# A change to a kernel

A Trainium2 kernel in raw Bass. Each change is traced through the code before it is run; then its result is given, and at the end why.

## The reference

~~~python
import numpy as np
import jax
import jax.numpy as jnp
def _softmax(x, axis=-1):
    return jax.nn.softmax(x, axis=axis)
def _gelu(x):
    return jax.nn.gelu(x, approximate=True)
def _silu(x):
    return jax.nn.silu(x)
def _sigmoid(x):
    return jax.nn.sigmoid(x)
def _layernorm(x, axis=-1, eps=1e-05):
    m = jnp.mean(x, axis=axis, keepdims=True)
    v = jnp.var(x, axis=axis, keepdims=True)
    return (x - m) / jnp.sqrt(v + eps)
def _scatter_add(tgt, idx, src, axis=0):
    return tgt.at[idx].add(src)
def _segment_sum(src, seg, n):
    return jax.ops.segment_sum(src, seg, n)
kernel_name = 'mk_flamingo_gated_d1_seqx_r4_712323'
def setup_inputs(seed: int=0):
    np.random.seed(seed)
    _w = jnp.asarray
    def _rec_inputs():
        import jax
        import jax.numpy as jnp
        _rk = jax.random.key(seed)
        x = -0.000125 + 0.9999 * jax.random.normal(jax.random.fold_in(_rk, 1), (2, 1024, 256), jnp.float32)
        _lenS = 1024 - jax.random.randint(jax.random.fold_in(_rk, 7), (2,), 0, max(1, 1024 // 4) + 1, jnp.int32)
        _lenS2 = 77 - jax.random.randint(jax.random.fold_in(_rk, 8), (2,), 0, max(1, 77 // 4) + 1, jnp.int32)
        _ctx_1024P = jax.random.normal(jax.random.fold_in(_rk, 11), (2, 16, 256), jnp.float32)
        _ctx_1024c = jax.random.dirichlet(jax.random.fold_in(_rk, 511), 0.3 * jnp.ones((16,), jnp.float32), (2, 77))
        _ctx_1024t = jnp.einsum('bsk,bkd->bsd', _ctx_1024c, _ctx_1024P)
        _ctx_1024t = _ctx_1024t * jax.lax.rsqrt(jnp.mean(jnp.square(_ctx_1024t)) + 1e-12) * 0.953939
        ctx_1024 = -1.52775e-05 + 0.999936 * (_ctx_1024t + 0.3 * jax.random.normal(jax.random.fold_in(_rk, 611), (2, 77, 256), jnp.float32))
        _validS = jnp.arange(1024)[None, :] < _lenS[:, None]
        _validS2 = jnp.arange(77)[None, :] < _lenS2[:, None]
        _causal = jnp.tril(jnp.ones((1024, 1024), dtype=bool))
        mask_BxS2_bk0 = jnp.logical_not(jnp.broadcast_to(_validS2[:, :], (2, 77)))
        _g = jax.random.normal(jax.random.fold_in(_rk, 9001), (2, 1), jnp.float32)
        _g = jnp.sign(_g) * jnp.maximum(jnp.abs(_g), 1.0) + (_g == 0) * 1.0
        g_xattn = _g[0]
        g_ffn = _g[1]
        return (x, ctx_1024, mask_BxS2_bk0, g_xattn, g_ffn)
    x, ctx_1024, mask_BxS2_bk0, g_xattn, g_ffn = _rec_inputs()
    def _L0_xattn_setup():
        import jax, jax.numpy as jnp
        import numpy as np
        B, L1, L2, H = (16, 512, 512, 256)
        key = jax.random.key(seed)
        kx, ky, km, kw, kb = jax.random.split(key, 5)
        x = jax.random.normal(kx, (B, L1, H), dtype=jnp.float32)
        y = jax.random.normal(ky, (B, L2, H), dtype=jnp.float32)
        y_mask = jax.random.randint(km, (B, L2), 0, 8) == 0
        stdv = 1.0 / np.sqrt(H)
        W = jax.random.uniform(kw, (H, H), minval=-stdv, maxval=stdv, dtype=jnp.float32)
        b = jax.random.uniform(kb, (H,), minval=-stdv, maxval=stdv, dtype=jnp.float32)
        return {'x': x, 'y': y, 'y_mask': y_mask, 'W': W, 'b': b}
    _L0_xattn_all = _L0_xattn_setup()
    _L0_xattn_in = {k: v for k, v in _L0_xattn_all.items() if k in ('W', 'b')}
    del _L0_xattn_all
    def _L0_ffn_setup():
        import jax, jax.numpy as jnp
        import numpy as np
        E = 8
        TOPK = 2
        H = 256
        I = 256
        ISH = I * 2
        B, S = (2, 256)
        key = jax.random.key(seed)
        ks = jax.random.split(key, 7)
        s = 0.02
        return {'hidden_states': jax.random.normal(ks[0], (B, S, H), jnp.float32), 'w_router': jax.random.normal(ks[1], (H, E), jnp.float32) * s, 'fc1_w': jax.random.normal(ks[2], (E, H, 2 * I), jnp.float32) * s, 'fc2_w': jax.random.normal(ks[3], (E, I, H), jnp.float32) * s, 'gate_w': jax.random.normal(ks[4], (H, ISH), jnp.float32) * s, 'up_w': jax.random.normal(ks[5], (H, ISH), jnp.float32) * s, 'down_w': jax.random.normal(ks[6], (ISH, H), jnp.float32) * s}
    _L0_ffn_all = _L0_ffn_setup()
    _L0_ffn_in = {k: v for k, v in _L0_ffn_all.items() if k in ('w_router', 'fc1_w', 'fc2_w', 'gate_w', 'up_w', 'down_w')}
    del _L0_ffn_all
    return {'x': x, 'ctx_1024': ctx_1024, 'mask_BxS2_bk0': mask_BxS2_bk0, 'g_xattn': g_xattn, 'g_ffn': g_ffn, 'L0_xattn_W': _L0_xattn_in['W'], 'L0_xattn_b': _L0_xattn_in['b'], 'L0_ffn_w_router': _L0_ffn_in['w_router'], 'L0_ffn_fc1_w': _L0_ffn_in['fc1_w'], 'L0_ffn_fc2_w': _L0_ffn_in['fc2_w'], 'L0_ffn_gate_w': _L0_ffn_in['gate_w'], 'L0_ffn_up_w': _L0_ffn_in['up_w'], 'L0_ffn_down_w': _L0_ffn_in['down_w']}
def reference(x, ctx_1024, mask_BxS2_bk0, g_xattn, g_ffn, L0_xattn_W, L0_xattn_b, L0_ffn_w_router, L0_ffn_fc1_w, L0_ffn_fc2_w, L0_ffn_gate_w, L0_ffn_up_w, L0_ffn_down_w):
    import jax
    import jax.numpy as jnp
    def _L0_xattn_ref(x, y, y_mask, W, b):
        import jax, jax.numpy as jnp
        import numpy as np
        B, L1, L2, H = (16, 512, 512, 256)
        x_proj = jax.nn.relu(jnp.einsum('bih,oh->bio', x, W) + b)
        y_proj = jax.nn.relu(jnp.einsum('bjh,oh->bjo', y, W) + b)
        scores = jnp.einsum('bih,bjh->bij', x_proj, y_proj)
        scores = jnp.where(y_mask[:, None, :], -jnp.inf, scores)
        alpha = jax.nn.softmax(scores, axis=-1)
        matched_seq = jnp.einsum('bij,bjh->bih', alpha, y)
        return matched_seq
    def _L0_ffn_ref(hidden_states, w_router, fc1_w, fc2_w, gate_w, up_w, down_w):
        import jax, jax.numpy as jnp
        import numpy as np
        E = 8
        TOPK = 2
        H = 256
        I = 256
        ISH = I * 2
        B, S = (2, 256)
        orig_shape = hidden_states.shape
        x = hidden_states.reshape(-1, orig_shape[-1])
        logits = x @ w_router
        top_logits, top_idx = jax.lax.top_k(logits, TOPK)
        scores = jax.nn.softmax(top_logits, axis=-1)
        flat_idx = top_idx.reshape(-1)
        sorted_idx = jnp.argsort(flat_idx)
        permuted = x[sorted_idx // TOPK]
        eid = flat_idx[sorted_idx]
        out_perm = jnp.zeros((permuted.shape[0], orig_shape[-1]), x.dtype)
        for e in range(E):
            m = (eid == e).astype(x.dtype)[:, None]
            h1 = permuted * m @ fc1_w[e]
            proj, gate = jnp.split(h1, 2, axis=-1)
            out_perm = out_perm + jax.nn.silu(proj) * gate @ fc2_w[e]
        unperm = jnp.zeros_like(out_perm).at[sorted_idx].set(out_perm)
        moe_out = (unperm.reshape(-1, TOPK, orig_shape[-1]) * scores[:, :, None]).sum(axis=1)
        moe_out = moe_out.reshape(orig_shape)
        shared = jax.nn.silu(hidden_states @ gate_w) * (hidden_states @ up_w) @ down_w
        return moe_out + shared
    x = x + jnp.tanh(g_xattn[0]) * _L0_xattn_ref(_layernorm(x, axis=-1), ctx_1024, mask_BxS2_bk0, L0_xattn_W, L0_xattn_b)
    x = x + jnp.tanh(g_ffn[0]) * _L0_ffn_ref(_layernorm(x, axis=-1), L0_ffn_w_router, L0_ffn_fc1_w, L0_ffn_fc2_w, L0_ffn_gate_w, L0_ffn_up_w, L0_ffn_down_w)
    return x
_drawn_inputs = setup_inputs
def setup_inputs(seed=0):
    import zlib
    import numpy as np
    out = dict(_drawn_inputs(seed))
    spreads = {}
    factors = {'L0_ffn_w_router': 7.616,
     'L0_ffn_fc1_w': 6.574,
     'L0_ffn_fc2_w': 6.602,
     'L0_ffn_gate_w': 3.303,
     'L0_ffn_up_w': 3.307,
     'L0_ffn_down_w': 3.268}
    for name, (base, spread) in spreads.items():
        noise = np.random.default_rng([zlib.crc32(name.encode()), seed]).standard_normal(out[name].shape)
        drawn = base * np.exp(spread * noise) if base else spread * noise
        out[name] = jnp.asarray(drawn.astype(out[name].dtype))
    for name, factor in factors.items():
        out[name] = (out[name] * factor).astype(out[name].dtype)
    return out
~~~

## The kernel

This version passes the check below. Parts that the changes do not touch are left out, as marked.

~~~python
import concourse.bass as bass
from concourse import mybir
from contextlib import ExitStack
# ... lines 4 to 9 stand in the diff
ACT = mybir.ActivationFunctionType
X = mybir.AxisListType.X
P = 128
B, S, D = 2, 1024, 256
# ... lines 14 to 16 left out
TOK = B * S
NT = TOK // P
TB = S // P
NG = 8
GT = NT // NG
GN = GT * P
K = D // P
FC = F // P
NS = 4
SN = TOK // NS
ST = SN // P
UNITS = NS * FC
# ... lines 29 to 34 stand in the diff
EPS = 1e-5
SCH = 6
WCH = 3 * E
CHUNKS = SCH + WCH
SLOTS = 4
LOADS = 8
SMALL = 2 + K + K * E
NH = 2
HT = NT // NH
IN_A = 7
HELD = 2
U0 = UNITS - HELD
MID = tuple(IN_A + 2 * i for i in range(5))
LAST = tuple(range(CHUNKS - 3, CHUNKS))
# ... lines 49 to 55 stand in the diff
    parts_v = parts.rearrange("(k g p t) d -> k g p t d", k=2, g=NS, t=ST)
    with ExitStack() as ctx:
        here = [16640]
        def at_byte(name, shape, dt, byte):
            return nc.alloc_sbuf_tensor_at(name, shape, dt, offset=byte)
        def sb(name, shape, dt=F32):
# ... lines 62 to 68 stand in the diff
        def sem(name):
            return ctx.enter_context(nc.semaphore(name))
        ew_hi_at = here[0]
        ew_hi = sb("ew_hi", [P, WCH, 512], F32R)
        ew_lo_at = here[0]
        ew_lo = sb("ew_lo", [P, WCH, 512], F32R)
        sw_at = here[0]
        sw_hi = sb("sw_hi", [P, SCH, 512], F32R)
# ... lines 77 to 83 stand in the diff
        ht_lo = sb("ht_lo", [P, K, TOK], F32R)
        act = sb("act", [P, 2, 512])
        act_hi_at = here[0]
# ... lines 87 to 89 left out
        sw_raw = at_byte("sw_raw", [P, SCH, 512], F32, sw_at + SCH * 2048)
        ew_raw = at_byte("ew_raw", [P, WCH, 512], F32, ew_lo_at)
        a1 = ew_hi_at + 12 * 2048
        xn = [at_byte(f"xn{i}", [P, GT, D], F32, a1 + 2048 * i) for i in range(2)]
        xt_hi = [at_byte(f"xt_hi{i}", [P, K, GN], F32R, a1 + 4096 + 2048 * i) for i in range(2)]
        xt_lo = [at_byte(f"xt_lo{i}", [P, K, GN], F32R, act_lo_at + 2048 * i) for i in range(2)]
        xp = [at_byte(f"xp{i}", [P, K, GN], F32, a1 + 8192 + 2048 * i) for i in range(2)]
        wt = at_byte("wt", [P, K, D], F32, a1 + 12288)
        wt_hi = at_byte("wt_hi", [P, K, D], F32R, act_hi_at)
        wt_lo = at_byte("wt_lo", [P, K, D], F32R, act_hi_at + 2048)
# ... lines 100 to 119 left out
        m_xt_hi = at_byte("m_xt_hi", [P, 2, D], F32R, ht_hi_at)
        m_xt_lo = at_byte("m_xt_lo", [P, 2, D], F32R, ht_hi_at + 2048)
# ... lines 122 to 124 left out
        ident = sb("ident", [P, P])
        ones = sb("ones", [P, P], BF16)
        before = sb("before", [P, P], BF16)
# ... lines 128 to 144 left out
        nb2 = sb("nb2", [P, NT])
        s_max = sb("s_max", [P, NT])
        s_sum = sb("s_sum", [P, NT])
        s_inv = sb("s_inv", [P, NT])
# ... lines 149 to 165 left out
        t_exp = sb("t_exp", [P, N_TILES])
        t_expm = sb("t_expm", [P, N_TILES])
        t_w = sb("t_w", [P, N_TILES], I32)
        t_off = sb("t_off", [P, N_TILES], I32)
        t_offf = sb("t_offf", [P, N_TILES])
        dst_tmp = sb("dst_tmp", [P, N_TILES])
        dst = sb("dst", [P, N_TILES], I32)
        w_t = sb("w_t", [P, N_TILES])
        pad_rows = sb("pad_rows", [P, ROW])
        assert here[0] <= 229376, here[0]
        bank = [ctx.enter_context(nc.psum_tensor(f"bank{i}", [P, 512], F32)) for i in range(8)]
# ... lines 177 to 194 stand in the diff
        def after(eng, name, value):
            if not (isinstance(value, int) and value <= 0):
                eng.wait_ge(s[name], value)
# ... lines 198 to 201 left out
        def at(t3, i):
            return t3[:, bass.ds(i, 1), :].rearrange("p a d -> p (a d)")
# ... lines 204 to 221 left out
        def _(sp):
            def load_x(g):
                b, t = g // (NG // B), GT * (g % (NG // B))
                sp.dma_start(acc[:, GT * g:GT * g + GT, :], x_v[b, :, t:t + GT, :]).then_inc(x_in[g], 16)
            sp.dma_start(acc[0:P // 2, 0:GT, :], x_v[0, 0:P // 2, 0:GT, :]).then_inc(x_in[0], 16)
            load_x(1)
            sp.dma_start(sm[:], small).then_inc(small_in, 16)
            sp.dma_start(mrow[:], mask).then_inc(mask_in, 16)
            sp.wait_ge(x_in[0], 32)
            for g in range(2, NG):
                load_x(g)
            for i in range(0, CHUNKS, 2):
                c = ORDER[i]
# ... lines 235 to 253 stand in the diff
                     for p in range(SLOTS)]
                for p in range(SLOTS):
                    sp.wait_ge(part_out[p], n[p])
                for g in range(NS):
                    if g >= 2:
                        sp.wait_ge(landed[g - 2], 16)
                    sp.dma_start(buf[:, ST * g:ST * g + ST, :], parts_v[part, g])\
                        .then_inc(landed[g], 16)
            for g in range(NS - 1):
                after(sp, "done", g + 1)
                b, t = g // (NS // B), ST * (g % (NS // B))
                sp.dma_start(out_v[b, :, t:t + ST, :], acc[:, ST * g:ST * g + ST, :]).then_inc(s["outs"], 16)
            after(sp, "dn_added", TOK // P)
            sp.dma_start(out_v[B - 1, :, TB - 2:TB, :], acc[:, NT - 2:NT, :]).then_inc(s["outs"], 16)
            for p in range(SLOTS):
                sp.wait_ge(part_out[p], 16 * ((N_TILES + SLOTS - 1 - p) // SLOTS))
            after(sp, "outs", 16 * (NS + 1))
        @block.gpsimd
        def _(pool):
            pool.memset(ident[:], 0.0).then_inc(s["const_i"], 1)
            pool.memset(half[:], -0.5).then_inc(s["const_m"], 1)
            pool.wait_ge(s["const_i"], 1)
            pool.affine_select(out=ident[:], in_=ident[:], compare_op=ALU.not_equal, fill=1.0, base=0,
                               pattern=[[-1, P]], channel_multiplier=1).then_inc(s["const_i"], 1)
            pool.wait_ge(s["const_m"], 1)
            pre = {"1": 0, "2": 0}
            def rstd(which, sl, ve, mv, nm, rs):
                n = sl.stop - sl.start
                pool.tensor_scalar(ve[:, sl], mv[:, sl, 1], EPS, None, ALU.add).then_inc(s["pre" + which], 1)
                pool.tensor_scalar(nm[:, sl], mv[:, sl, 0], -1.0, None, ALU.mult).then_inc(s["pre" + which], 1)
# ... lines 284 to 289 left out
            def norm_first(g):
                after(pool, "rstd1", g + 1)
                after(pool, "xt_ps", g - 1)
                for j in range(GT):
                    i = GT * g + j
                    pool.tensor_scalar(xn[g % 2][:, j, :], acc[:, i, :], nm1[:, i:i + 1], rs1[:, i:i + 1],
                                       ALU.add, ALU.mult).then_inc(s["xn_ready"], 1)
            def rstd_second(g):
                pool.wait_ge(s["mean2"], g + 1)
                sl = slice(GT * g, GT * g + GT)
                rstd("2", sl, ve2, mv2, nm2, rs2).then_inc(s["pow2"], 1)
                pool.wait_ge(s["pow2"], g + 1)
                pool.tensor_tensor(out=nb2[:, sl], in0=nm2[:, sl], in1=rs2[:, sl], op=ALU.mult).then_inc(s["rstd2"], 1)
# ... lines 303 to 312 left out
            def constants():
                pool.wait_ge(s["const_c"], 1)
                pool.affine_select(out=before[:], in_=ones[:], compare_op=ALU.is_gt, fill=0.0, base=0,
                                   pattern=[[1, P]], channel_multiplier=-1).then_inc(s["const_c"], 1)
                for t_, step_, n_, base_, by_row in ((e_m8, 1, E, -E, 0), (e_reg, REGION, E, 0, 0),
                                                     (tix, 1, N_TILES, 0, 0), (e9, 1, E + 1, 0, 0),
# ... lines 319 to 325 stand in the diff
                pool.memset(pad_rows[:, D + 1:ROW], 0.0).then_inc(s["const_r"], 3)
            def weight_fields(h):
                sl = slice(HT * h, HT * h + HT)
                after(pool, "tg_half", 2)
                after(pool, "w_tanh", h + 1)
                pool.tensor_scalar(hrows[:, sl, D + 2], wsm[:, 3, sl], tgh[:, 0:1], tgh[:, 0:1], ALU.mult, ALU.add)\
                    .then_inc(s["fields"], 1)
                pool.tensor_scalar(hrows[:, sl, D + 3], wsm[:, 3, sl], tgh[:, 1:2], None, ALU.mult)\
# ... lines 334 to 349 stand in the diff
                if t + 2 < NG:
                    norm_first(t + 2)
                if 0 <= t - 2:
# ... lines 353 to 389 left out
        def _(a):
            a.dma_start(acc[P // 2:P, 0:GT, :], x_v[0, P // 2:P, 0:GT, :]).then_inc(x_in[0], 16)
# ... lines 392 to 394 left out
            def hi(out_, in_, name):
                return a.activation(out_, in_, ACT.Identity).then_inc(s[name], 1)
# ... lines 397 to 408 left out
            def cut_context():
                a.wait_ge(y_in, 16)
                after(a, "tanh_g", 1)
                a.activation(y_hi[:], y_raw[:], ACT.Identity, scale=tg[0:J, 0:1]).then_inc(s["y_h"], 1)
# ... lines 413 to 421 left out
            def project_relu(g):
                after(a, "sc_ps", g - 1)
                for o in range(K):
                    after(a, "xp_ps", K * g + o + 1)
                    a.activation(xp[g % 2][:, o, :], BP[o][:, 0:GN], ACT.Relu, bias=bcol[:, o:o + 1])\
                        .then_inc(s["xp"], 1)
            def softmax_exp(g):
                after(a, "sc_max", g + 1)
                for j in range(GT):
                    i = GT * g + j
                    a.activation(s_in[g % 2][:, j, :], s_in[g % 2][:, j, :], ACT.Exp, bias=s_max[:, i:i + 1],
                                 accum_out=s_sum[:, i:i + 1]).then_inc(s["sc_exp"], 1)
            def copy_eT(g):
                after(a, "eT_ps", g + 1)
                after(a, "mt_ps", g - 1)
                hi(eT_hi[g % 2][:], bank[3][0:J, 0:GN], "eT_h")
            def norm_second(g):
# ... lines 439 to 446 stand in the diff
            def silu(n):
                after(a, "gate_ps", n + 1)
                after(a, "act_l", n - 1)
                a.activation(act[:, n % 2, :], GU[n % 2][0][:], ACT.Silu).then_inc(s["sil"], 1)
            def silu_hi(n):
                after(a, "prod", n + 1)
                after(a, "dn_ps", n - 1)
                hi(act_hi[:, n % 2, :], act[:, n % 2, :], "act_h")
            def weight_tanh(h):
                sl = slice(HT * h, HT * h + HT)
# ... lines 457 to 462 left out
            for t in range(NG):
# ... lines 464 to 472 left out
                if t == 3:
                    norm_second(0)
                if 4 <= t < NG - 1:
# ... lines 476 to 481 stand in the diff
            norm_second(NG - 3)
            softmax_exp(NG - 1)
# ... lines 484 to 500 stand in the diff
                    weight_tanh(1)
                silu(n)
                more = 3 if n < 6 else 2
                for j in range(i, i + more):
                    cut_hi(j)
# ... lines 506 to 514 stand in the diff
                a.activation(act[:, p, 0:I], M_H[p][:, 0:I], ACT.Silu).then_inc(s["m_sil"], 1)
            def m_a(t, p):
                after(a, "aT_ps", t + 1)
                after(a, "y2_ps", t - 1)
                hi(act_hi[:, p, 0:I], M_A[:, 0:I], "aT_h")
            def m_y(t, p):
                after(a, "y2_ps", t + 1)
                after(a, "w_f", t + 1)
                if t >= SLOTS:
                    a.wait_ge(part_out[t % SLOTS], 16 * (t // SLOTS))
# ... lines 525 to 532 stand in the diff
            m_x(2, 0)
            m_silu(1, 1)
            after(a, "dn_ps", U0)
            m_a(0, 0)
            m_x(3, 1)
            for t in range(2, N_TILES):
                m_silu(t, t % 2)
                m_a(t - 1, 1 - t % 2)
                if t + 2 < N_TILES:
                    m_x(t + 2, t % 2)
                m_y(t - 2, t % 2)
            m_a(N_TILES - 1, (N_TILES - 1) % 2)
            for t in (N_TILES - 2, N_TILES - 1):
                m_y(t, t % 2)
            after(a, "aT_ps", N_TILES)
# ... lines 548 to 553 left out
            a.dma_start(out_v[B - 1, :, TB - ST:TB - 2, :], acc[:, NT - ST:NT - 2, :]).then_inc(s["outs"], 16)
        @block.vector
        def _(v):
            TT, TS, STT = v.tensor_tensor, v.tensor_scalar, v.scalar_tensor_tensor
            def lo(out_, in_, hi_, name):
                return TT(out_, in_, hi_.bitcast(F32), ALU.subtract).then_inc(s[name], 1)
            def stats_first(g):
                v.wait_ge(x_in[g], 16 if g else 32)
                for j in range(GT):
                    v.bn_stats(st1[:, GT * g + j, :], acc[:, GT * g + j, :]).then_inc(s["stats1"], 1)
# ... lines 564 to 567 left out
            def softmax_in(g):
                after(v, "sc_ps", g + 1)
                after(v, "eT_ps", g - 1)
                TT(s_in[g % 2][:], bank[2][:, 0:GT * J].rearrange("p (t j) -> p t j", t=GT),
                   bc_mid(mbias[:, batch_of(g), :], GT), ALU.add).then_inc(s["sc_in"], 1)
                after(v, "sc_in", g + 1)
                v.tensor_reduce(s_max[:, GT * g:GT * g + GT], s_in[g % 2][:], X, ALU.max, negate=True)\
                    .then_inc(s["sc_max"], 1)
            def softmax_out(g):
                sl = slice(GT * g, GT * g + GT)
                after(v, "sc_exp", GT * (g + 1))
                v.reciprocal(s_inv[:, sl], s_sum[:, sl]).then_inc(s["s_inv"], 1)
            def residual(g):
                after(v, "mt_ps", g + 1)
                after(v, "s_inv", g + 1)
                for j in range(GT):
                    i = GT * g + j
                    STT(out=acc[:, i, :], in0=bank[4][:, j * D:j * D + D], scalar=s_inv[:, i:i + 1], in1=acc[:, i, :],
                        op0=ALU.mult, op1=ALU.add).then_inc(s["resid"], 1)
            def stats_second(g):
                for j in range(GT):
                    after(v, "resid", GT * g + j + 1)
                    v.bn_stats(st2[:, GT * g + j, :], acc[:, GT * g + j, :]).then_inc(s["stats2"], 1)
                after(v, "stats2", GT * g + GT)
                for j in range(GT):
                    ins = v.bn_aggr(mv2[:, GT * g + j, :], st2[:, GT * g + j, :])
                ins.then_inc(s["mean2"], 1)
            def turn_x(g):
                after(v, "xt_h", g + 1)
                lo(xt_lo[g % 2][:].rearrange("p k n -> p (k n)"), bank[0][:],
                   xt_hi[g % 2][:].rearrange("p k n -> p (k n)"), "xt_l")
# ... lines 599 to 604 stand in the diff
                lo(ht_lo[:, :, sl], bank[5][:].rearrange("p (k n) -> p k n", k=K), ht_hi[:, :, sl], "ht_l")
            def product(n):
                after(v, "sil", n + 1)
                after(v, "up_ps", n + 1)
                if n // FC < NS - 1:
                    TT(act[:, n % 2, :], act[:, n % 2, :], GU[n % 2][1][:], ALU.mult).then_inc(s["prod"], 1)
                else:
                    STT(out=act[:, n % 2, :], in0=act[:, n % 2, :], scalar=tg[:, 1:2], in1=GU[n % 2][1][:],
                        op0=ALU.mult, op1=ALU.mult).then_inc(s["prod"], 1)
            def product_lo(n):
                after(v, "act_h", n + 1)
                after(v, "dn_ps", n - 1)
                lo(act_lo[:, n % 2, :], act[:, n % 2, :], act_hi[:, n % 2, :], "act_l")
            def add_down(g):
                after(v, "dn_ps", FC * g + FC if g < NS - 1 else 0)
                for j in range(ST):
                    i = ST * g + j
                    down_ = BD[g][j // 2][:, (j % 2) * D:(j % 2) * D + D]
                    if g < NS - 1:
                        STT(out=acc[:, i, :], in0=down_, scalar=tg[:, 1:2], in1=acc[:, i, :],
                            op0=ALU.mult, op1=ALU.add).then_inc(s["dn_added"], 1)
                    else:
                        after(v, "last_ps", j // 2 + 1)
                        TT(acc[:, i, :], acc[:, i, :], down_, ALU.add).then_inc(s["dn_added"], 1)
            v.wait_ge(x_in[0], 32)
            for j in range(GT):
                v.bn_stats(st1[:, j, :], acc[:, j, :]).then_inc(s["stats1"], 1)
# ... lines 632 to 634 left out
                TS(ve1[:, j:j + 1], mv1[:, j, 1:2], EPS, None, ALU.add).then_inc(s["var_first"], 1)
# ... lines 636 to 647 left out
            TS(mbias[:], mrow[:], -BIG, None, ALU.mult).then_inc(s["mask_b"], 1)
# ... lines 649 to 651 left out
            TS(tgh[:, 0:1], tg[:, 1:2], 0.5, None, ALU.mult).then_inc(s["tg_half"], 1)
            TS(tgh[:, 1:2], tg[:, 1:2], -1.0 / TOK, None, ALU.mult).then_inc(s["tg_half"], 1)
# ... lines 654 to 674 left out
            def second_choice(h):
# ... lines 676 to 678 left out
                TT(pick[:, sl, :], oh[:, 0], oh[:, 1], ALU.add).then_inc(s["picked"], 1)
            def weigh(h):
                sl = slice(HT * h, HT * h + HT)
                after(v, "picked", h + 1)
                TT(wsm[:, 0, sl], idx[:, 0, sl], idx[:, 1, sl], ALU.is_lt).then_inc(s["wts"], 1)
                TT(wsm[:, 1, sl], mx[:, 0, sl], mx[:, 1, sl], ALU.subtract).then_inc(s["wts"], 1)
                TT(hrows[:, sl, D + 1], idx[:, 0, sl], idx[:, 1, sl], ALU.min).then_inc(s["low_expert"], 1)
# ... lines 686 to 688 left out
            def slots(h, ps):
                after(v, "rank_ps", h + 1)
                rk = ps[:, 0:HT * E].rearrange("p (t e) -> p t e", e=E)
                TT(place[:], rk, bc_mid(e_reg[:], HT), ALU.add).then_inc(s["placed"], 1)
# ... lines 693 to 705 left out
            for t in range(1, NG):
# ... lines 707 to 713 left out
                if t == 1:
                    after(v, "y_h", 1)
                    STT(out=y_lo[:], in0=y_raw[:], scalar=tg[0:J, 0:1], in1=y_hi[:].bitcast(F32), op0=ALU.mult,
                        op1=ALU.subtract).then_inc(s["y_l"], 1)
# ... lines 718 to 729 left out
                if 3 <= t < NG - 1:
                    turn_x(t + 1)
                if t == 3:
# ... lines 733 to 738 stand in the diff
            residual(NG - 2)
# ... lines 740 to 746 stand in the diff
            residual(NG - 1)
            stats_second(NG - 1)
            product_lo(0)
# ... lines 750 to 763 stand in the diff
            cut_later(4)
            slots(1, bank[5])
            v.tensor_copy(cnt[:], bank[5][:, HT * E:(HT + 1) * E]).then_inc(s["tb"], 1)
            product_lo(4)
            product(5)
            add_down(0)
            cut_later(5)
            product_lo(5)
# ... lines 772 to 774 left out
            then(TS(cnti[:, 1, :], cnt[:], float(P - 1), None, ALU.add), "tb")
            then(TS(cnti[:, 2, :], cnti[:, 1, :], 7, None, ALU.arith_shift_right), "tb")
# ... lines 777 to 782 left out
            for k in range(2):
                TS(turns_f[:, k, :], down3[:], cum[:, 3, E - 2 + k:E - 1 + k], None, ALU.add).then_inc(s["tb"], 1)
# ... lines 785 to 789 left out
            TS(turns_n[:], turns_i[:], 2, 4, ALU.arith_shift_right, ALU.logical_shift_left).then_inc(s["tiles_known"], 1)
            then(TT(cmp9[:, :, 0:E], bc_mid(cum[:, 3, :], N_TILES), bc_last(tix[:], E), ALU.is_le), "tb")
            then(v.tensor_reduce(t_exp[:], cmp9[:, :, 0:E], X, ALU.add), "tb")
            TS(t_w[:], t_exp[:], float(E - 1), None, ALU.min).then_inc(s["tiles_known"], 1)
            TS(t_expm[:], t_exp[:], -float(E), None, ALU.add).then_inc(s["t_expm"], 1)
            then(TT(cum[:, 4, :], cum[:, 3, :], cum[:, 0, :], ALU.subtract), "tb")
            product(7)
            then(STT(out=cum[:, 2, :], in0=cum[:, 4, :], scalar=-float(P), in1=e_reg[:], op0=ALU.mult, op1=ALU.add), "tb")
            v.memset(cmp9b[:, :, E], float(PAD_ROW)).then_inc(s["tb"], 1)
            n["tb"] += 1
            then(STT(out=cmp9b[:, :, 0:E], in0=bc_last(tix[:], E), scalar=float(P), in1=bc_mid(cum[:, 2, :], N_TILES),
                     op0=ALU.mult, op1=ALU.add), "tb")
            product_lo(7)
            cut_later(7)
            then(TT(cmp9[:], bc_mid(e9[:], N_TILES), bc_last(t_exp[:], E + 1), ALU.is_equal), "tb")
            then(TT(cmp9b[:], cmp9b[:], cmp9[:], ALU.mult), "tb")
            then(v.tensor_reduce(t_offf[:], cmp9b[:], X, ALU.add), "tb")
            v.tensor_copy(t_off[:], t_offf[:]).then_inc(s["tiles_known"], 1)
            for u in range(8, U0 - 1):
                product(u)
                if u % FC == 1:
                    add_down(u // FC - 1)
# ... lines 812 to 829 stand in the diff
            def m_a(t, p):
# ... lines 831 to 838 stand in the diff
            m_x(2, 0)
            add_down(NS - 2)
            m_prod(1, 1)
# ... lines 842 to 845 left out
            for t in range(2, N_TILES):
                m_prod(t, t % 2)
                m_a(t - 1, 1 - t % 2)
                if t + 2 < N_TILES:
                    m_x(t + 2, t % 2)
                    m_dst(t + 2)
            m_a(N_TILES - 1, (N_TILES - 1) % 2)
            def add_low(g):
# ... lines 854 to 856 left out
                TT(acc[:, sl, :], acc[:, sl, :], low_buf[:, sl, :], ALU.add).then_inc(s["low_added"], 1)
            def add_high(g):
# ... lines 859 to 861 left out
                TT(acc[:, sl, :], acc[:, sl, :], high_buf[:, sl, :], ALU.add).then_inc(s["done"], 1)
# ... lines 863 to 877 left out
        def _(pe):
# ... lines 879 to 897 left out
            def turn_x(g):
# ... lines 899 to 906 left out
                ins.then_inc(s["xt_ps"], 1)
            def project(g):
# ... lines 909 to 911 left out
                for i, (w_, x_) in enumerate(((wt_hi, xt_hi), (wt_lo, xt_hi), (wt_hi, xt_lo))):
                    if i == 2:
                        after(pe, "xt_l", g + 1)
                    for o in range(K):
# ... lines 916 to 918 left out
                        if i == 2:
                            ins.then_inc(s["xp_ps"], 1)
            def scores(g):
# ... lines 922 to 929 left out
                ins.then_inc(s["sc_ps"], 1)
            def turn_e(g):
# ... lines 932 to 935 left out
                ins.then_inc(s["eT_ps"], 1)
            def matched(g):
                after(pe, "y_l", 1)
                after(pe, "eT_l", g + 1)
                after(pe, "resid", GT * g)
                b = batch_of(g)
                for j in range(GT):
                    ins = mm3(bank[4][:, j * D:j * D + D],
                              lambda k: both(eT_hi[g % 2], eT_lo[g % 2], full_, slice(j * P, j * P + P)),
                              lambda k: both(y_hi, y_lo, full_, b, full_), 1)
                ins.then_inc(s["mt_ps"], 1)
            def turn_h(g):
                after(pe, "h_ready", GT * (g + 1))
                after(pe, "yp_r", K)
                after(pe, "ht_l", g)
# ... lines 951 to 957 stand in the diff
                for j in range(GT):
                    i = GT * g + j
                    at_ = i * 2 * E
                    for k in range(K):
                        pe.matmul(bank[6][:, at_:at_ + 2 * E], ht_hi[:, k, i * P:(i + 1) * P], wr[:, k, :],
                                  start=k == 0, stop=False, skip_group_check=True)
                        ins = pe.matmul(bank[6][:, at_:at_ + E], ht_lo[:, k, i * P:(i + 1) * P], wr[:, k, 0:E],
                                        start=False, stop=k == K - 1, skip_group_check=True)
                ins.then_inc(s["lg_ps"], 1)
            def rank_in_tile(h, ps):
                here_ = HT * h
                pe.matmul(ps[:, 0:HT * E], before[:], pick[:, here_:here_ + HT, :].rearrange("p t e -> p (t e)"),
                          start=True, stop=False, skip_group_check=True)
            def rank_past(h, ps, j):
                t0, t1 = max(0, j + 1 - HT * h), HT + 1 if h == NH - 1 else HT
# ... lines 973 to 980 left out
            def shared_in(ps, n, c, name):
                g, f = n // FC, n % FC
                mm3(ps[:], lambda k: both(sw_hi, sw_lo, full_, c + k, slice(f * P, f * P + P)),
                    lambda k: both(ht_hi, ht_lo, full_, k, slice(g * SN, (g + 1) * SN)), K).then_inc(s[name], 1)
# ... lines 985 to 1048 left out
            def add_high():
                pe.wait_ge(high_in[NS - 1], 16)
# ... lines 1051 to 1092 left out
            after(pe, "eT_l", NG)
# ... lines 1094 to 1099 left out
            after(pe, "resid", NT)
# ... lines 1101 to 1103 left out
            turn_h(NG - 1)
            down(1)
            router(NG - 1)
# ... lines 1107 to 1125 stand in the diff
                    lambda k: weights(e, k, 0, 512), K).then_inc(s["h1_ps"], 1)
            def m_turn_a(t, p):
                after(pe, "m_prod", t + 1)
                after(pe, "aT_l", t)
                for k in range(K):
                    ins = pe.transpose(M_A[:, k * P:(k + 1) * P], act[:, p, k * P:(k + 1) * P], ident[:])
                ins.then_inc(s["aT_ps"], 1)
            def m_down(t, p, e):
                after(pe, "aT_l", t + 1)
                after(pe, "y_sb", t - 1)
                mm3(M_Y[p][:, 0:D], lambda k: both(act_hi, act_lo, full_, p, slice(k * P, k * P + P)),
                    lambda k: weights(e, 2, k * D, k * D + D), K).then_inc(s["y2_ps"], 1)
            after(pe, "slots", NH)
# ... lines 1139 to 1168 stand in the diff
                    e.append(expert_of(t + 1))
                    m_up(t + 1, 1 - p, e[t + 1])
            m_turn_a(N_TILES - 1, (N_TILES - 1) % 2)
            for t in (N_TILES - 2, N_TILES - 1):
                m_down(t, t % 2, e[t])
            after(pe, "aT_l", N_TILES)
            gate_up(U0)
            after(pe, "m_prod", N_TILES)
            gate_up(U0 + 1)
            down(U0)
            down(U0 + 1)
# ... lines 1180 to 1212 left out
~~~

## The check

Each version is built for the chip and then run in the instruction-level simulator with its race detector on. The run must end, and the outputs must be finite and agree with the reference within bounds. A version can fail by a data race, a semaphore race, a deadlock, NaN or inf, wrong values, a read of memory that it has not written, or a refusal by the build. The simulator fills memory that was never written with NaN and refuses most reads of bytes that still belong to an earlier tile.

## Change 1, to the kernel above

~~~diff
--- before.py
+++ after.py
@@ -4,6 +4,7 @@
 F32 = mybir.dt.float32
 F32R = mybir.dt.float32r
 BF16 = mybir.dt.bfloat16
+F16 = mybir.dt.float16
 I32 = mybir.dt.int32
 U8 = mybir.dt.uint8
 ALU = mybir.AluOpType
@@ -29,6 +30,7 @@
 REGION = TOK + P
 PAD_ROW = E * REGION
 ROW = D + 4
+UP = 2048.0
 N_TILES = (2 * TOK + E * (P - 1)) // P
 NOWHERE = 1.0e6
 BIG = 1.0e30
@@ -49,7 +51,7 @@
 LATER = {3: 1, 4: 1, 5: 1, 6: 1, 7: 1, 8: 1, 9: 2, 10: 2, 11: 2, 12: 3}
 ORDER = list(range(SCH + 8)) + list(range(SCH + 12, CHUNKS)) + list(range(SCH + 8, SCH + 12))
 def build(nc, x, ctx_t, ctx_in, mask, small, W_t, chunks, out):
-    rows = nc.dram_tensor("rows", [PAD_ROW + P, ROW], F32).ap()
+    rows = nc.dram_tensor("rows", [PAD_ROW + P, 2 * ROW], F16).ap()
     parts = nc.dram_tensor("parts", [2 * TOK, D], F32).ap()
     x_v = x.rearrange("b (p t) d -> b p t d", t=TB)
     out_v = out.rearrange("b (p t) d -> b p t d", t=TB)
@@ -62,7 +64,7 @@
             n = 1
             for d in shape[1:]:
                 n *= d
-            n *= 2 if dt is BF16 else 1 if dt is U8 else 4
+            n *= 2 if dt in (BF16, F16) else 1 if dt is U8 else 4
             h = at_byte(name, shape, dt, here[0])
             here[0] += (n + 31) // 32 * 32
             return h
@@ -77,7 +79,9 @@
         sw_lo = sb("sw_lo", [P, SCH, 512], F32R)
         acc = sb("acc", [P, NT, D])
         hrows_at = here[0]
-        hrows = sb("hrows", [P, NT, ROW])
+        hrows = sb("hrows", [P, NT + GT, ROW])
+        xt16 = at_byte("xt16", [P, LOADS, 2 * K, P], F16, hrows_at)
+        xinfo = at_byte("xinfo", [P, LOADS, 4], F32, hrows_at + LOADS * 1024)
         ht_hi_at = here[0]
         ht_hi = sb("ht_hi", [P, K, TOK], F32R)
         ht_lo_at = here[0]
@@ -177,18 +181,19 @@
         GU = ((bank[0], bank[1]), (bank[2], bank[3]))
         BD = ((bank[4], bank[7]), (bank[5], bank[6]), (bank[4], bank[7]), (bank[5], bank[6]))
         BP = (bank[1], bank[7])
-        M_H, M_Y, M_A, M_X = (bank[2], bank[3]), (bank[4], bank[7]), bank[1], bank[0]
+        M_H, M_Y, M_A = (bank[2], bank[3]), (bank[4], bank[7]), bank[1]
         names = """const_i const_c const_r const_m stats1 mean1 mean_first var_first rstd_first pre1 rstd1 xn_first xn_ready yp_ps yp_r tanh_g tg_half mask_b wr_h wr_l
-            xt_ps xt_h xt_l wt_h wt_l y_h y_l xp_ps xp sc_ps sc_in sc_max sc_exp eT_ps eT_h eT_l mt_ps s_inv resid stats2 mean2 pre2 pow2 rstd2 h_ready
+            xt_ps xt_h xt_l wt_h wt_l y_h y_l xp_ps xp sc_ps sc_in sc_max sc_exp eT_ps eT_h eT_l mt_ps s_inv resid stats2 mean2 pre2 pow2 rstd2 h_ready h_hi h_lo
             hT_ps ht_h ht_l lg_ps lg_read rt picked rank_ps placed wts low_expert w_sign w_tanh fields slots t_expm scattered pads tb tiles_known
             chunk_h chunk_lp chunk_lv gate_ps up_ps sil prod act_h act_l dn_ps dn_added
-            xT_ps xT_h xT_l h1_ps m_sil m_prod aT_ps aT_h aT_l y2_ps y_sb dst_t dst_f w_f
+            xT_h xT_l h1_ps m_sil m_prod aT_ps aT_h aT_l y2_ps y_sb dst_t dst_f w_f
             low_added done last_ps outs""".split()
         s = {n: sem(n) for n in names}
         x_in = [sem(f"x_in{g}") for g in range(NG)]
         small_in, wt_in, yT_in, y_in, mask_in = (sem(n) for n in ("small_in", "wt_in", "yT_in", "y_in", "mask_in"))
         chunk_in = [sem(f"chunk_in{i}") for i in range(CHUNKS // 2)]
         tile_in = [sem(f"tile_in{i}") for i in range(LOADS)]
+        info_in = [sem(f"info_in{i}") for i in range(LOADS)]
         part_out = [sem(f"part_out{i}") for i in range(SLOTS)]
         low_in = [sem(f"low_in{g}") for g in range(NS)]
         high_in = [sem(f"high_in{g}") for g in range(NS)]
@@ -235,19 +240,23 @@
                 to = sw_raw[:, c:c + 2, :] if c < SCH else ew_raw[:, c - SCH:c - SCH + 2, :]
                 sp.dma_start(to, chunks[c:c + 2].rearrange("c p n -> p c n")).then_inc(chunk_in[i // 2], 16)
             after(sp, "const_r", 6)
-            sp.dma_start(rows[PAD_ROW:PAD_ROW + P, :], pad_rows[:]).then_inc(s["pads"], 16)
+            sp.dma_start(rows[PAD_ROW:PAD_ROW + P, :], pad_rows[:].bitcast(F16)).then_inc(s["pads"], 16)
             after(sp, "tb", 2)
             for e in range(E):
                 c = sp.value_load(cnti[0:1, 0, e:e + 1], min_val=0, max_val=TOK)
-                sp.dma_start(rows[bass.ds(c + e * REGION, P), :], pad_rows[:]).then_inc(s["pads"], 16)
+                sp.dma_start(rows[bass.ds(c + e * REGION, P), :], pad_rows[:].bitcast(F16)).then_inc(s["pads"], 16)
             after(sp, "pads", 16 * (E + 1))
             after(sp, "scattered", 16 * 2 * NT)
             after(sp, "tiles_known", 3)
             for t in range(N_TILES):
-                after(sp, "xT_ps", t - LOADS + 1)
+                after(sp, "xT_h", t - LOADS + 1)
+                after(sp, "xT_l", t - LOADS + 1)
                 after(sp, "w_f", t - LOADS + 1)
                 off = sp.value_load(t_off[0:1, t:t + 1], min_val=0, max_val=PAD_ROW)
-                sp.dma_start(hrows[:, t % LOADS, :], rows[bass.ds(off, P), :]).then_inc(tile_in[t % LOADS], 16)
+                sp.dma_start_transpose(xt16[:, t % LOADS], rows[bass.ds(off, P), 0:2 * D])\
+                    .then_inc(tile_in[t % LOADS], 16)
+                sp.dma_start(xinfo[:, t % LOADS, :].bitcast(F16), rows[bass.ds(off, P), 2 * D:2 * ROW])\
+                    .then_inc(info_in[t % LOADS], 16)
             for part, landed, buf in ((0, low_in, low_buf), (1, high_in, high_buf)):
                 least = (TOK if part == 0 else 2 * TOK) // P // SLOTS
                 n = [sp.value_load(turns_n[0:1, part, p:p + 1], min_val=16 * least, max_val=16 * N_TILES)
@@ -319,7 +328,7 @@
                                                      (down3, -1, SLOTS, SLOTS - 1, 0)):
                     pool.iota(t_[:], pattern=[[step_, n_]], base=base_, channel_multiplier=by_row,
                               allow_small_or_imprecise_dtypes=True).then_inc(s["const_c"], 1)
-                pool.iota(hrows[:, :, D].rearrange("p (g t) -> p g t", g=NS), pattern=[[SN, NS], [1, ST]], base=0,
+                pool.iota(hrows[:, 0:NT, D].rearrange("p (g t) -> p g t", g=NS), pattern=[[SN, NS], [1, ST]], base=0,
                           channel_multiplier=ST, allow_small_or_imprecise_dtypes=True).then_inc(s["const_r"], 1)
                 pool.memset(pad_rows[:, 0:D], 0.0).then_inc(s["const_r"], 1)
                 pool.memset(pad_rows[:, D:D + 1], NOWHERE).then_inc(s["const_r"], 1)
@@ -334,16 +343,16 @@
                     .then_inc(s["fields"], 1)
             def scatter(h, n0, n1):
                 if n0 == 0:
-                    after(pool, "h_ready", HT * (h + 1))
                     after(pool, "fields", 2 * (h + 1))
                     after(pool, "low_expert", h + 1)
                     after(pool, "const_r", 6)
                     after(pool, "slots", h + 1)
                 for n in range(n0, n1):
                     k, i = n % 2, n // 2
+                    after(pool, "h_lo", (HT * h + i) // GT + 1)
                     pool.indirect_dma_start(
                         out=rows, out_offset=bass.IndirectOffsetOnAxis(ap=slot[:, h, k, i:i + 1], axis=0),
-                        in_=hrows[:, HT * h + i, :], in_offset=None, bounds_check=PAD_ROW - 1, oob_is_err=False,
+                        in_=hrows[:, HT * h + i, :].bitcast(F16), in_offset=None, bounds_check=PAD_ROW - 1, oob_is_err=False,
                     ).then_inc(s["scattered"], 16)
             done = 0
             for t in range(NG):
@@ -439,8 +448,15 @@
                 after(a, "rstd2", g + 1)
                 for j in range(GT):
                     i = GT * g + j
-                    a.activation(hrows[:, i, 0:D], acc[:, i, :], ACT.Identity, bias=nb2[:, i:i + 1],
+                    a.activation(hrows[:, i + GT, 0:D], acc[:, i, :], ACT.Identity, bias=nb2[:, i:i + 1],
                                  scale=rs2[:, i:i + 1]).then_inc(s["h_ready"], 1)
+            def high_part(g):
+                after(a, "h_ready", GT * (g + 1))
+                after(a, "hT_ps", g)
+                after(a, "h_lo", g)
+                i = GT * g
+                a.activation(hrows[:, i:i + GT, 0:D // 2].bitcast(F16), hrows[:, i + GT:i + 2 * GT, 0:D], ACT.Identity, scale=UP)\
+                    .then_inc(s["h_hi"], 1)
             def turn_h(g):
                 after(a, "hT_ps", g + 1)
                 hi(ht_hi[:, :, g * GN:(g + 1) * GN], bank[5][:].rearrange("p (k n) -> p k n", k=K), "ht_h")
@@ -476,6 +492,8 @@
                     copy_xt(t + 1)
                 if 4 <= t:
                     norm_second(t - 3)
+                if 5 <= t:
+                    high_part(t - 5)
                 for i in range(done, done + chunks_at(t)):
                     cut_hi(i)
                 done += chunks_at(t)
@@ -484,17 +502,22 @@
             turn_h(NG - 4)
             copy_eT(NG - 1)
             weight_tanh(0)
+            high_part(3)
             silu(0)
             turn_h(NG - 3)
+            high_part(4)
             norm_second(NG - 2)
             silu(1)
             silu_hi(0)
             turn_h(NG - 2)
             silu_hi(1)
+            high_part(5)
             norm_second(NG - 1)
             silu(2)
             turn_h(NG - 1)
             silu_hi(2)
+            high_part(6)
+            high_part(7)
             i = IN_A
             for n in range(3, U0 - 1):
                 if n == 5:
@@ -506,9 +529,10 @@
                 i += more
                 silu_hi(n)
             def m_x(t, p):
-                after(a, "xT_ps", t + 1)
+                a.wait_ge(tile_in[t % LOADS], 16 * (t // LOADS + 1))
                 after(a, "h1_ps", t - 1)
-                hi(m_xt_hi[:, p, :], M_X[:, 0:D], "xT_h")
+                a.activation(m_xt_hi[:, p, :].rearrange("p (k n) -> p k n", k=K), xt16[:, t % LOADS, 0:K, :],
+                             ACT.Identity, scale=1.0 / UP).then_inc(s["xT_h"], 1)
             def m_silu(t, p):
                 after(a, "h1_ps", t + 1)
                 after(a, "aT_ps", t - 1)
@@ -525,8 +549,8 @@
                 a.activation(y_out[:, t % SLOTS, :], M_Y[p][:, 0:D], ACT.Identity, scale=w_t[:, t:t + 1])\
                     .then_inc(s["y_sb"], 1)
             silu(U0 - 1)
+            silu_hi(U0 - 1)
             m_x(0, 0)
-            silu_hi(U0 - 1)
             m_x(1, 1)
             after(a, "act_l", U0)
             m_silu(0, 0)
@@ -599,6 +623,11 @@
             def turn_e(g):
                 after(v, "eT_h", g + 1)
                 lo(eT_lo[g % 2][:], bank[3][0:J, 0:GN], eT_hi[g % 2][:], "eT_l")
+            def low_part(g):
+                after(v, "h_hi", g + 1)
+                i = GT * g
+                STT(out=hrows[:, i:i + GT, D // 2:D].bitcast(F16), in0=hrows[:, i + GT:i + 2 * GT, 0:D], scalar=UP,
+                    in1=hrows[:, i:i + GT, 0:D // 2].bitcast(F16), op0=ALU.mult, op1=ALU.subtract).then_inc(s["h_lo"], 1)
             def turn_h(g):
                 after(v, "ht_h", g + 1)
                 sl = slice(g * GN, (g + 1) * GN)
@@ -733,6 +762,8 @@
                     stats_first(6)
                 if t == 4:
                     stats_first(7)
+                if 6 <= t:
+                    low_part(t - 6)
             softmax_in(NG - 1)
             second_choice(0)
             weigh(0)
@@ -740,7 +771,9 @@
             turn_h(NG - 4)
             turn_e(NG - 1)
             slots(0, bank[7])
+            low_part(2)
             turn_h(NG - 3)
+            low_part(3)
             stats_second(NG - 2)
             softmax_out(NG - 1)
             product(0)
@@ -750,14 +783,18 @@
             product(1)
             turn_h(NG - 2)
             product_lo(1)
+            low_part(4)
             product(2)
             turn_h(NG - 1)
             product_lo(2)
+            low_part(5)
             read_logits(1)
             first_choice(1)
             product(3)
             second_choice(1)
             product_lo(3)
+            low_part(6)
+            low_part(7)
             cut_later(3)
             weigh(1)
             product(4)
@@ -812,18 +849,20 @@
                 cut_later(u)
                 product_lo(u)
             def m_x(t, p):
-                after(v, "xT_h", t + 1)
-                lo(m_xt_lo[:, p, :], M_X[:, 0:D], m_xt_hi[:, p, :], "xT_l")
+                v.wait_ge(tile_in[t % LOADS], 16 * (t // LOADS + 1))
+                after(v, "h1_ps", t - 1)
+                TS(m_xt_lo[:, p, :].rearrange("p (k n) -> p k n", k=K), xt16[:, t % LOADS, K:2 * K, :], 1.0 / UP,
+                   None, ALU.mult).then_inc(s["xT_l"], 1)
             def m_dst(t):
                 i = t % LOADS
-                v.wait_ge(tile_in[i], 16 * (t // LOADS + 1))
+                v.wait_ge(info_in[i], 16 * (t // LOADS + 1))
                 after(v, "t_expm", 1)
-                TS(dst_tmp[:, t:t + 1], hrows[:, i, D + 1:D + 2], t_expm[:, t:t + 1], float(TOK),
+                TS(dst_tmp[:, t:t + 1], xinfo[:, i, 1:2], t_expm[:, t:t + 1], float(TOK),
                    ALU.not_equal, ALU.mult).then_inc(s["dst_t"], 1)
                 after(v, "dst_t", t + 1)
-                TT(dst[:, t:t + 1], dst_tmp[:, t:t + 1], hrows[:, i, D:D + 1], ALU.add).then_inc(s["dst_f"], 1)
-                STT(out=w_t[:, t:t + 1], in0=dst_tmp[:, t:t + 1], scalar=hrows[:, i, D + 3:D + 4],
-                    in1=hrows[:, i, D + 2:D + 3], op0=ALU.mult, op1=ALU.add).then_inc(s["w_f"], 1)
+                TT(dst[:, t:t + 1], dst_tmp[:, t:t + 1], xinfo[:, i, 0:1], ALU.add).then_inc(s["dst_f"], 1)
+                STT(out=w_t[:, t:t + 1], in0=dst_tmp[:, t:t + 1], scalar=xinfo[:, i, 3:4],
+                    in1=xinfo[:, i, 2:3], op0=ALU.mult, op1=ALU.add).then_inc(s["w_f"], 1)
             def m_prod(t, p):
                 after(v, "m_sil", t + 1)
                 TT(act[:, p, 0:I], act[:, p, 0:I], M_H[p][:, I:2 * I], ALU.mult).then_inc(s["m_prod"], 1)
@@ -831,8 +870,8 @@
                 after(v, "aT_h", t + 1)
                 lo(act_lo[:, p, 0:I], M_A[:, 0:I], act_hi[:, p, 0:I], "aT_l")
             product(U0 - 1)
+            product_lo(U0 - 1)
             m_x(0, 0)
-            product_lo(U0 - 1)
             m_x(1, 1)
             m_dst(0)
             m_prod(0, 0)
@@ -951,7 +990,7 @@
                 for k in range(K):
                     for j in range(GT):
                         ins = pe.transpose(bank[5][:, k * GN + j * P:k * GN + j * P + P],
-                                           hrows[:, GT * g + j, k * P:(k + 1) * P], ident[:])
+                                           hrows[:, GT * g + GT + j, k * P:(k + 1) * P], ident[:])
                 ins.then_inc(s["hT_ps"], 1)
             def router(g):
                 after(pe, "ht_l", g + 1)
@@ -1107,19 +1146,13 @@
             gate_up(3)
             for n in range(4, U0 - 1):
                 gate_up_down(n, n - 2)
-            def m_turn_x(t, p):
-                i = t % LOADS
-                pe.wait_ge(tile_in[i], 16 * (t // LOADS + 1))
-                after(pe, "xT_l", t)
-                for k in range(K):
-                    ins = pe.transpose(M_X[:, k * P:(k + 1) * P], hrows[:, i, k * P:(k + 1) * P], ident[:])
-                ins.then_inc(s["xT_ps"], 1)
             def expert_of(t):
                 return nc.values_load(t_w[0:1, bass.ds(t, 1)], engines=(mybir.EngineType.PE,), min_val=0,
                                       max_val=E - 1, skip_runtime_bounds_check_because="t_w is held to 0..E-1")
             def weights(e, c, lo_, hi_):
                 return tuple(at(w, 3 * e + c)[:, lo_:hi_] for w in (ew_hi, ew_lo))
             def m_up(t, p, e):
+                after(pe, "xT_h", t + 1)
                 after(pe, "xT_l", t + 1)
                 after(pe, "m_prod", t - 1)
                 mm3(M_H[p][:], lambda k: both(m_xt_hi, m_xt_lo, full_, p, slice(k * P, k * P + P)),
@@ -1139,30 +1172,23 @@
             after(pe, "tb", 1)
             gate_up(U0 - 1)
             down(U0 - 3)
-            after(pe, "sil", U0 - 1)
-            m_turn_x(0, 0)
             down(U0 - 2)
-            m_turn_x(1, 1)
             after(pe, "chunk_lp", IN_A + len(MID + LAST))
             after(pe, "chunk_lv", CHUNKS - IN_A - len(MID + LAST))
             after(pe, "sil", U0)
             after(pe, "tiles_known", 3)
             e = [expert_of(0)]
             m_up(0, 0, e[0])
-            m_turn_x(2, 0)
             down(U0 - 1)
             after(pe, "prod", U0)
             e.append(expert_of(1))
             m_up(1, 1, e[1])
-            m_turn_x(3, 1)
             m_turn_a(0, 0)
             e.append(expert_of(2))
             m_up(2, 0, e[2])
             after(pe, "dn_added", ST * 3)
             for t in range(2, N_TILES):
                 p = t % 2
-                if t + 2 < N_TILES:
-                    m_turn_x(t + 2, p)
                 m_turn_a(t - 1, 1 - p)
                 m_down(t - 2, p, e[t - 2])
                 if t + 1 < N_TILES:
~~~

### Trace

1. Hunks in diff order.
- `F16`, `UP = 2048.0`; `rows` becomes F16 with `2 * ROW` columns; `sb` sizes F16 at 2 bytes.
- `hrows` grows from NT = 16 to 18 rows per partition. `xt16` and `xinfo` overlay its start.
- Bank 0 loses its name `M_X`. Semaphore `xT_ps` goes; `h_hi`, `h_lo` and `info_in[8]` come.
- SP: pad writes are bitcast to F16. Tile loads become a transposing DMA plus an info DMA, and their slot-reuse waits change.
- Pool: the iota covers `0:NT`; `scatter` waits on `h_lo` per group and not on `h_ready`.
- ACT: `norm_second` writes rows `i + GT`; `high_part` is new and placed at eight points; `m_x` reads `xt16`; `silu_hi(U0 - 1)` moves up.
- DVE: `low_part` is new and placed at eight points; `m_x` and `m_dst` read `xt16` and `xinfo`; `product_lo(U0 - 1)` moves up.
- PE: `turn_h` reads rows `+ GT`; `m_turn_x` is removed with its waits; `m_up` waits on `xT_h` too.

2. Space. `hrows` grows by 2 rows × 260 × 4 = 2080 bytes. The total cannot be formed from the printed lines, and the growth is small. `xt16` takes 8 × 4 × 128 × 2 = 8192 bytes and `xinfo` 8 × 16 = 128, ending at 8320, which is exactly row 8 (8 × 1040). Both fit inside `hrows`.

3. Do the shifted rows collide? The fp32 data of group g sits in rows 2g+2 and 2g+3. `high_part(g)` writes rows 2g and 2g+1, columns `0:D // 2` (256 halves), where the fp32 data of group g−1 lies. That data has three later readers: PE `turn_h(g-1)`, covered by `after(a, "hT_ps", g)`, and ACT's own `high_part(g-1)` and DVE `low_part(g-1)`, both covered by `after(a, "h_lo", g)`, since `low_part(g-1)` waits for `h_hi` of its group. For g = 1 these are `hT_ps` ≥ 1 and `h_lo` ≥ 1. `low_part(g)` writes the other half of the same rows after `h_hi` ≥ g+1, which implies those waits. The memory ordering holds. The field columns `D:D+4` are untouched by all three.

4. The new waits tie ACT and DVE together in both directions: `high_part(g)` needs `low_part(g-1)`, and `low_part(g)` needs `high_part(g)`. Does the issue order on the two queues allow that? The PSUM page of the Trainium skill says the ScalarE and VectorE queues are strict FIFO, so an instruction held by a wait holds everything behind it.

5. ACT order from the diff: in the loop, t = 5, 6, 7 issue `high_part(0)`, `(1)`, `(2)`. Then come `turn_h(4)`, `copy_eT(7)`, `weight_tanh(0)`, `high_part(3)`, `silu(0)`, `turn_h(5)`, `high_part(4)`, `norm_second(6)`, `silu(1)`, `silu_hi(0)`, `turn_h(6)`, `silu_hi(1)`, `high_part(5)`, `norm_second(7)`, `silu(2)`, `turn_h(7)`, `silu_hi(2)`, `high_part(6)`, `high_part(7)`. After these stands `for n in range(3, U0 - 1):` with `silu(3)` first among the silus.

6. DVE order: t = 6, 7 issue `low_part(0)`, `(1)`. Later come `slots(0, bank[7])`, `low_part(2)`, `turn_h(5)`, `low_part(3)`, …, `product(1)`, `turn_h(6)`, `product_lo(1)`, `low_part(4)`, `product(2)`, `turn_h(7)`, `product_lo(2)`, `low_part(5)`, `read_logits(1)`, `first_choice(1)`, `product(3)`, `second_choice(1)`, `product_lo(3)`, `low_part(6)`, `low_part(7)`.

7. First trips. `high_part(0)` waits on `h_ready` ≥ 2 only, its other two values being 0. `high_part(1)` at t = 6 needs `low_part(0)`, at the end of DVE's t = 6. Could DVE before that point need an ACT `cut_hi` issued after `high_part(1)`? The DVE cuts counted by `chunk_lv` number 30 − 7 − 8 = 15, and the values of `LATER` sum to 15 and start at unit 3. So DVE cuts nothing in that loop. Parts of the loop are left out, but no printed line closes a cycle there.

8. Middle trips. `high_part(3)` needs `h_lo` ≥ 3, that is `low_part(2)`. Before it, DVE needs `ht_h` ≥ 5 and `eT_h` ≥ 8, both issued by ACT earlier. `high_part(4)` needs `low_part(3)`, behind DVE `turn_h(5)`; ACT `turn_h(5)` comes before. `high_part(5)` needs `low_part(4)`, behind `product_lo(1)`, which waits `act_h` ≥ 2; `silu_hi(1)` comes before. `high_part(6)` needs `low_part(5)`, behind `product_lo(2)`, which waits `act_h` ≥ 3; `silu_hi(2)` comes before. All of these can advance.

9. Last trip. `high_part(7)` executes `after(a, "h_lo", 7)`. `h_lo` is raised once per `low_part`, and only there, so 7 needs `low_part(6)`. On DVE that stands behind `product(3)`, which begins with `after(v, "sil", 3 + 1)`. `sil` is raised once per `silu`, and ACT has issued only `silu(0)`, `silu(1)` and `silu(2)` by then, so it stands at 3. `silu(3)` is behind `high_part(7)` on ACT.

10. Is there a way out? `after` skips only integer values ≤ 0, and both 7 and 4 are positive. The ACT hunk runs without a gap from `turn_h(NG - 4)` to `if n == 5:`, and the DVE hunk without a gap from `product(1)` to `cut_later(3)`. No other `silu` or `low_part` call can slip between. ACT waits for `h_lo` = 7 while it is 6; DVE waits for `sil` = 4 while it is 3. Even past `product(3)`, `product_lo(3)` would want `act_h` ≥ 4 from `silu_hi(3)`, also behind `high_part(7)`. The cycle is closed on every schedule.

11. Remaining places.
- Tile loads: `xt16` overwrites rows 0–7 after `scattered` ≥ 16·2·NT, and each scatter waited for `h_lo` of its group. Ordered.
- The transpose is issued from SP, 2-byte, with 128 partitions, into SBUF at steps of 1024 bytes, which fits the DMA page's constraints. Only SP transposes. Whether the builder takes the 3-D destination is not shown.
- Slot reuse waits on `xT_h`, `xT_l` and `w_f`, which cover all readers of `xt16` and `xinfo`.
- `m_x` writes `m_xt_hi`/`m_xt_lo` after `h1_ps` ≥ t−1, covering the PE reader two tiles back. `m_up` waits on both new counts.
- Scale: multiplying by 2048 keeps layer-normed values well under the F16 maximum, and the split in two halves keeps about 22 bits.

12. Weighing. The memory order of the new split is sound, and the new load path shows no certain fault; a build refusal of the transpose is the only earlier risk, and nothing printed points to it. The wait of `high_part(7)` on `low_part(6)`, placed before `silu(3)`, against `product(3)` placed before `low_part(6)`, makes ACT and DVE wait on each other for ever. The forecast is a deadlock.

Verdict before the run: it deadlocks (chance of passing: 3 in 100).

### Result

The version produced NaN or inf.

~~~text
NonfiniteError: hrows_54 has 10 nan elements, 0.015024038461538462%
~~~

## Trying a fix

The message gives 10 as 0.015024% of a tensor, hence 66560 elements: 128 partitions times 520, one `hrows` row viewed as F16. `scatter` reads it through `.bitcast(F16)`. Columns 512 to 519 are halves of the four fp32 fields. The low half of a weight in `D + 2` or `D + 3` has all five F16 exponent bits set about once in 32; 256 weights give about 8 NaN. The data is sound and its type is wrong. `rows` as F16 set it off, and the pad and `xinfo` copies share the slip. F32 copies cure all: a finite F16 upper half cannot fill fp32's exponent. Only the transpose needs F16. The scatter ran before step 9's real deadlock; `low_part(6)` must precede `product(3)`.

~~~diff
--- before.py
+++ after.py
@@ -52,5 +52,6 @@
 ORDER = list(range(SCH + 8)) + list(range(SCH + 12, CHUNKS)) + list(range(SCH + 8, SCH + 12))
 def build(nc, x, ctx_t, ctx_in, mask, small, W_t, chunks, out):
-    rows = nc.dram_tensor("rows", [PAD_ROW + P, 2 * ROW], F16).ap()
+    rows = nc.dram_tensor("rows", [PAD_ROW + P, ROW], F32).ap()
+    rows16 = rows.bitcast(F16)
     parts = nc.dram_tensor("parts", [2 * TOK, D], F32).ap()
     x_v = x.rearrange("b (p t) d -> b p t d", t=TB)
@@ -241,9 +242,9 @@
                 sp.dma_start(to, chunks[c:c + 2].rearrange("c p n -> p c n")).then_inc(chunk_in[i // 2], 16)
             after(sp, "const_r", 6)
-            sp.dma_start(rows[PAD_ROW:PAD_ROW + P, :], pad_rows[:].bitcast(F16)).then_inc(s["pads"], 16)
+            sp.dma_start(rows[PAD_ROW:PAD_ROW + P, :], pad_rows[:]).then_inc(s["pads"], 16)
             after(sp, "tb", 2)
             for e in range(E):
                 c = sp.value_load(cnti[0:1, 0, e:e + 1], min_val=0, max_val=TOK)
-                sp.dma_start(rows[bass.ds(c + e * REGION, P), :], pad_rows[:].bitcast(F16)).then_inc(s["pads"], 16)
+                sp.dma_start(rows[bass.ds(c + e * REGION, P), :], pad_rows[:]).then_inc(s["pads"], 16)
             after(sp, "pads", 16 * (E + 1))
             after(sp, "scattered", 16 * 2 * NT)
@@ -254,7 +255,7 @@
                 after(sp, "w_f", t - LOADS + 1)
                 off = sp.value_load(t_off[0:1, t:t + 1], min_val=0, max_val=PAD_ROW)
-                sp.dma_start_transpose(xt16[:, t % LOADS], rows[bass.ds(off, P), 0:2 * D])\
+                sp.dma_start_transpose(xt16[:, t % LOADS], rows16[bass.ds(off, P), 0:2 * D])\
                     .then_inc(tile_in[t % LOADS], 16)
-                sp.dma_start(xinfo[:, t % LOADS, :].bitcast(F16), rows[bass.ds(off, P), 2 * D:2 * ROW])\
+                sp.dma_start(xinfo[:, t % LOADS, :], rows[bass.ds(off, P), D:ROW])\
                     .then_inc(info_in[t % LOADS], 16)
             for part, landed, buf in ((0, low_in, low_buf), (1, high_in, high_buf)):
@@ -353,5 +354,5 @@
                     pool.indirect_dma_start(
                         out=rows, out_offset=bass.IndirectOffsetOnAxis(ap=slot[:, h, k, i:i + 1], axis=0),
-                        in_=hrows[:, HT * h + i, :].bitcast(F16), in_offset=None, bounds_check=PAD_ROW - 1, oob_is_err=False,
+                        in_=hrows[:, HT * h + i, :], in_offset=None, bounds_check=PAD_ROW - 1, oob_is_err=False,
                     ).then_inc(s["scattered"], 16)
             done = 0
@@ -791,8 +792,8 @@
             read_logits(1)
             first_choice(1)
+            low_part(6)
             product(3)
             second_choice(1)
             product_lo(3)
-            low_part(6)
             low_part(7)
             cut_later(3)
~~~

Every plain copy of a row now carries fp32 words that are finite, and the transposing load reads only the first 512 F16 columns, which hold the two finite parts. `low_part(6)` needs `h_hi` at 7, raised by `high_part(6)` ahead of `high_part(7)` on ACT, so `h_lo` reaches 7 and `silu(3)` follows. No space or count changes. The F16 view of a DRAM tensor and the so far unreached transposing load are the remaining risks. Chance of passing: 72 in 100.

The patched version passed the check.

The run confirms that the typed views and the new order together pass; no run tested either alone, and none was on a chip. The retyping moves the same bytes, so it only quiets the check; moving `low_part(6)` opens a cycle that the code closes. The word "must" in "must precede" is too strong: `high_part(7)` behind `silu_hi(3)` would also open it. The pad copies held only finite halves. Nothing of the change is given up.

## Why change 1 failed

The deciding rule comes from the message: the simulator tests a DMA's elements in the dtype of the access pattern. Before the change `rows` and the scatter's source were both F32, so the field columns were tested as the numbers they are.

The second fault has its own rule. ACT and DVE run their queues in order, so a wait must not depend on an instruction that stands behind the other queue's wait on work still behind the first wait. Before the change ACT had no wait on `h_lo`.

On a chip the copy should do no harm: the DMA page makes memcpy the default and a cast only a matter of differing dtypes, and both sides were F16. Not run.

The trace in hindsight. Step 11 is where the miss lies. Its scatter line, "each scatter waited for `h_lo` of its group", checked order only; step 3 had noted the field columns as "untouched" and stopped. The trace never asked what those fp32 columns hold when both sides of the copy are viewed as F16.

Step 12 also ranked wrongly: a build refusal of the transpose was not "the only earlier risk". Scatters of half 0 need `h_lo` of at most 7 // 2 + 1 = 4, and `low_part(3)` precedes `product(0)`, so the NaN can be met before the stall. Its line "the new load path shows no certain fault" missed the same slip: the load into `xinfo` copies the same weight columns in an F16 view.

The cycle of steps 9 and 10 stands in the code of the failing version. It is a second fault, not run to its end, and would hang a chip as well. The patched version lacks it, since `low_part(6)` now precedes `product(3)`: it needs `h_hi` of 7 from `high_part(6)`, which stands before `high_part(7)` on ACT. `low_part(7)` keeps its place, since `high_part(7)` no longer waits on anything behind `product(3)`.

To carry over. Where a change bitcasts a mixed row to a narrower float for a copy, check every column's bits in the new dtype, since this checker tests the viewed values for NaN. Rank a certain deadlock against what runs before it.
